# Feed-forward phase: order of the ScalarE passes over each hidden PSUM bank, and the semaphores that pace the ring between TensorE, ScalarE, VectorE and GpSimd

A Trainium2 kernel in raw Bass, reviewed for correctness before it was run.

## The reference

~~~python
import numpy as np
import jax
import jax.numpy as jnp
def _softmax(x, axis=-1):
    return jax.nn.softmax(x, axis=axis)
def _gelu(x):
    return jax.nn.gelu(x, approximate=True)
def _silu(x):
    return jax.nn.silu(x)
def _sigmoid(x):
    return jax.nn.sigmoid(x)
def _layernorm(x, axis=-1, eps=1e-05):
    m = jnp.mean(x, axis=axis, keepdims=True)
    v = jnp.var(x, axis=axis, keepdims=True)
    return (x - m) / jnp.sqrt(v + eps)
def _scatter_add(tgt, idx, src, axis=0):
    return tgt.at[idx].add(src)
def _segment_sum(src, seg, n):
    return jax.ops.segment_sum(src, seg, n)
kernel_name = 'mk_seq_postln_d1_jaxref_r4_7253f3'
def setup_inputs(seed: int=0):
    np.random.seed(seed)
    _w = jnp.asarray
    def _L0_attn_setup():
        import jax, jax.numpy as jnp
        import numpy as np
        B, N, C, H = (4, 2048, 256, 16)
        D = C // H
        EPS = 1e-05
        key = jax.random.key(seed)
        ks = jax.random.split(key, 10)
        s = 1.0 / np.sqrt(C)
        return {'x': jax.random.normal(ks[0], (B, N, C), jnp.float32), 'Wq': jax.random.uniform(ks[1], (C, C), jnp.float32, -s, s), 'bq': jax.random.uniform(ks[2], (C,), jnp.float32, -s, s), 'Wk': jax.random.uniform(ks[3], (C, C), jnp.float32, -s, s), 'bk': jax.random.uniform(ks[4], (C,), jnp.float32, -s, s), 'Wv': jax.random.uniform(ks[5], (C, C), jnp.float32, -s, s), 'bv': jax.random.uniform(ks[6], (C,), jnp.float32, -s, s), 'Wo': jax.random.uniform(ks[7], (C, C), jnp.float32, -s, s), 'bo': jax.random.uniform(ks[8], (C,), jnp.float32, -s, s), 'ln_g': jnp.ones((C,), jnp.float32), 'ln_b': jnp.zeros((C,), jnp.float32)}
    _L0_attn_in = _L0_attn_setup()
    def _L0_ffn_setup():
        import jax, jax.numpy as jnp
        import numpy as np
        LN_EPS = 1e-05
        def layer_norm(x, g, b):
            mu = jnp.mean(x, axis=-1, keepdims=True)
            var = jnp.mean(jnp.square(x - mu), axis=-1, keepdims=True)
            return (x - mu) * jax.lax.rsqrt(var + LN_EPS) * g + b
        def ternary_quant(w):
            scale = 1.0 / jnp.clip(jnp.mean(jnp.abs(w)), 1e-05)
            wq = jnp.clip(jnp.round(w * scale), -1.0, 1.0) / scale
            return w + jax.lax.stop_gradient(wq - w)
        key = jax.random.key(seed)
        ks = jax.random.split(key, 3)
        dim, hidden = (256, 1024)
        B, S = (8, 256)
        x = jax.random.normal(ks[0], (B, S, dim), dtype=jnp.float32)
        w1 = jax.random.normal(ks[1], (hidden, dim), dtype=jnp.float32) * 0.02
        w2 = jax.random.normal(ks[2], (dim, hidden), dtype=jnp.float32) * 0.02
        return {'x': x, 'ln1_g': jnp.ones((dim,), jnp.float32), 'ln1_b': jnp.zeros((dim,), jnp.float32), 'w1': w1, 'b1': jnp.zeros((hidden,), jnp.float32), 'ln2_g': jnp.ones((hidden,), jnp.float32), 'ln2_b': jnp.zeros((hidden,), jnp.float32), 'w2': w2, 'b2': jnp.zeros((dim,), jnp.float32)}
    _L0_ffn_in = _L0_ffn_setup()
    _d = {'L0_attn_x': _L0_attn_in['x'], 'L0_attn_Wq': _L0_attn_in['Wq'], 'L0_attn_bq': _L0_attn_in['bq'], 'L0_attn_Wk': _L0_attn_in['Wk'], 'L0_attn_bk': _L0_attn_in['bk'], 'L0_attn_Wv': _L0_attn_in['Wv'], 'L0_attn_bv': _L0_attn_in['bv'], 'L0_attn_Wo': _L0_attn_in['Wo'], 'L0_attn_bo': _L0_attn_in['bo'], 'L0_attn_ln_g': _L0_attn_in['ln_g'], 'L0_attn_ln_b': _L0_attn_in['ln_b'], 'L0_ffn_ln1_g': _L0_ffn_in['ln1_g'], 'L0_ffn_ln1_b': _L0_ffn_in['ln1_b'], 'L0_ffn_w1': _L0_ffn_in['w1'], 'L0_ffn_b1': _L0_ffn_in['b1'], 'L0_ffn_ln2_g': _L0_ffn_in['ln2_g'], 'L0_ffn_ln2_b': _L0_ffn_in['ln2_b'], 'L0_ffn_w2': _L0_ffn_in['w2'], 'L0_ffn_b2': _L0_ffn_in['b2']}
    _x0 = _d['L0_attn_x']
    _d['L0_attn_x'] = jax.random.normal(jax.random.fold_in(jax.random.key(seed), 1), (8, 1024, 256), dtype=_x0.dtype)
    del _x0
    return _d
def reference(L0_attn_x, L0_attn_Wq, L0_attn_bq, L0_attn_Wk, L0_attn_bk, L0_attn_Wv, L0_attn_bv, L0_attn_Wo, L0_attn_bo, L0_attn_ln_g, L0_attn_ln_b, L0_ffn_ln1_g, L0_ffn_ln1_b, L0_ffn_w1, L0_ffn_b1, L0_ffn_ln2_g, L0_ffn_ln2_b, L0_ffn_w2, L0_ffn_b2):
    def _L0_attn_ref(x, Wq, bq, Wk, bk, Wv, bv, Wo, bo, ln_g, ln_b):
        import jax, jax.numpy as jnp
        import numpy as np
        B, N, C, H = (4, 2048, 256, 16)
        D = C // H
        EPS = 1e-05
        b, n, c = x.shape
        q = x @ Wq.T + bq
        k = x @ Wk.T + bk
        v = x @ Wv.T + bv
        split = lambda z: z.reshape(b, n, H, D).transpose(0, 2, 1, 3)
        q, k, v = (split(q), split(k), split(v))
        q = jax.nn.softmax(q, axis=-1)
        k = jax.nn.softmax(k, axis=-2)
        state = jnp.einsum('bhnd,bhne->bhde', k, v)
        out = jnp.einsum('bhnd,bhde->bhne', q, state)
        out = out.transpose(0, 2, 1, 3).reshape(b, n, c)
        mu = out.mean(-1, keepdims=True)
        var = out.var(-1, keepdims=True)
        out = (out - mu) * jax.lax.rsqrt(var + EPS) * ln_g + ln_b
        return out @ Wo.T + bo
    def _L0_ffn_ref(x, ln1_g, ln1_b, w1, b1, ln2_g, ln2_b, w2, b2):
        import jax, jax.numpy as jnp
        import numpy as np
        LN_EPS = 1e-05
        def layer_norm(x, g, b):
            mu = jnp.mean(x, axis=-1, keepdims=True)
            var = jnp.mean(jnp.square(x - mu), axis=-1, keepdims=True)
            return (x - mu) * jax.lax.rsqrt(var + LN_EPS) * g + b
        def ternary_quant(w):
            scale = 1.0 / jnp.clip(jnp.mean(jnp.abs(w)), 1e-05)
            wq = jnp.clip(jnp.round(w * scale), -1.0, 1.0) / scale
            return w + jax.lax.stop_gradient(wq - w)
        h = layer_norm(x, ln1_g, ln1_b)
        h = jnp.einsum('bsd,hd->bsh', h, ternary_quant(w1)) + b1
        h = jax.nn.gelu(h, approximate=False)
        h = layer_norm(h, ln2_g, ln2_b)
        out = jnp.einsum('bsh,dh->bsd', h, ternary_quant(w2)) + b2
        return out
    x = L0_attn_x
    x = _layernorm(x + _L0_attn_ref(x, L0_attn_Wq, L0_attn_bq, L0_attn_Wk, L0_attn_bk, L0_attn_Wv, L0_attn_bv, L0_attn_Wo, L0_attn_bo, L0_attn_ln_g, L0_attn_ln_b), axis=-1)
    x = _layernorm(x + _L0_ffn_ref(x, L0_ffn_ln1_g, L0_ffn_ln1_b, L0_ffn_w1, L0_ffn_b1, L0_ffn_ln2_g, L0_ffn_ln2_b, L0_ffn_w2, L0_ffn_b2), axis=-1)
    return x
_drawn_inputs = setup_inputs
def setup_inputs(seed=0):
    import zlib
    import numpy as np
    out = dict(_drawn_inputs(seed))
    spreads = {'L0_attn_ln_g': (1.0, 0.2),
     'L0_attn_ln_b': (0.0, 0.1),
     'L0_ffn_ln1_g': (1.0, 0.2),
     'L0_ffn_ln1_b': (0.0, 0.1),
     'L0_ffn_b1': (0.0, 0.1),
     'L0_ffn_ln2_g': (1.0, 0.2),
     'L0_ffn_ln2_b': (0.0, 0.1),
     'L0_ffn_b2': (0.0, 0.1)}
    factors = {'L0_attn_bq': 8.0, 'L0_attn_bk': 8.0}
    for name, (base, spread) in spreads.items():
        noise = np.random.default_rng([zlib.crc32(name.encode()), seed]).standard_normal(out[name].shape)
        drawn = base * np.exp(spread * noise) if base else spread * noise
        out[name] = jnp.asarray(drawn.astype(out[name].dtype))
    for name, factor in factors.items():
        out[name] = (out[name] * factor).astype(out[name].dtype)
    return out
~~~

## The kernel before

This version failed with a data race:

~~~text
PsumBankConflict: PSUM bank conflict (core 0): DVE READ(hps) and the earlier Activation READ(hps) both use PSUM bank 0, partitions 0-31, and nothing orders them: the earlier instruction is Activation instruction #344 and engine DVE is only synchronized with Activation instructions through #343. Two engines may not access one 2048-byte PSUM bank within the same 32-partition quadrant at the same time, reads included and whether or not their bytes overlap (here partitions 0-127 on Activation and 0-127 on DVE): the bank is one single-ported RAM per partition and the hardware does not arbitrate. On trn2 the NEFF runs to completion and NRT reports TRAINIUM_NC_ERROR_TYPE_PSUM_COLLISION (NRT_EXEC_COMPLETED_WITH_ERR, code 1004), a colliding read can return corrupted data and a colliding Activation or DVE write is mostly dropped; measured for every pairing of a PE write, an Activation read or write and a DVE read or write in one block, clean across quadrants and across banks. Order the two with a semaphore wait, or put them on different banks. (neuron-cc's scheduler fences such pairs, in a pass concourse does not run; Tile serializes the accesses to each PSUM bank.)
Prior Instruction I-4389 : ACT Activation out=[dt.float32@ff_sq_set:[[4096, 128], [1, 512]]] in=[dt.float32@hps_set:[[1536, 128], [1, 512]], 0, 1, 0] func=ActivationFunctionType.Square  update:S[ff_sq_ok]++1
[cut]
~~~

Parts that the change does not touch are left out, as marked.

~~~python
from contextlib import ExitStack
import numpy as np
import concourse.bass as bass
from concourse import mybir
F32 = mybir.dt.float32
F32R = mybir.dt.float32r
ALU = mybir.AluOpType
ACT = mybir.ActivationFunctionType
AX_X = mybir.AxisListType.X
P = 128
EPS = 1e-5
ROUNDER = 1.5 * 2.0 ** 23
VEC = {}
_at = 0
for _name, _n in (("bk", 2), ("ln_g", 2), ("ln_b", 2), ("ln1_g", 2), ("ln1_b", 2),
                  ("b1", 8), ("ln2_g", 8), ("ln2_b", 8)):
    VEC[_name] = (_at, _n)
    _at += _n
NVEC = _at
ROW = {"bq": 0, "bv": 1, "bo": 2, "b2": 3}
def wait_for(eng, semaphore, count):
    if not isinstance(count, int) or count > 0:
        eng.wait_ge(semaphore, count)
class Kept:
    def __init__(self, nc, ctx, C, F):
        def sb(name, shape, dt=F32):
            return ctx.enter_context(nc.sbuf_tensor(name, shape, dt))
# ... lines 28 to 31 left out
        T = F * (C // P) // C
# ... lines 33 to 40 left out
def attention_phase(nc, kept, x_tok, x_chan, wq, wk, wv, wo, w1, w2, vecs_d, rows_d, ident_d, mask_d, x1_scratch):
    NB, _, T, C = x_tok.shape
    N = T * P
    CH = C // P
    D = 16
    HEADS = C // D
    PAIRS = T // 2
    GROUP = 4
    NG = T // GROUP
    F = w1.shape[2]
    FC = F // P
    RW = C + P
    assert NB % 2 == 0 and CH == 2 and T == 8
    with ExitStack() as ctx:
        def sb(name, shape, dt=F32):
            return ctx.enter_context(nc.sbuf_tensor(name, shape, dt))
        def sem(name):
            return ctx.enter_context(nc.semaphore(name))
        ring = ctx.enter_context(nc.psum_tensor("ring", [P, 4, 512], F32))
        aps = ctx.enter_context(nc.psum_tensor("aps", [P, 2, 512], F32))
        qps = ctx.enter_context(nc.psum_tensor("qps", [P, 512], F32))
        sps = ctx.enter_context(nc.psum_tensor("sps", [P, 512], F32))
# ... lines 63 to 161 left out
        f_tern_out = [kept.t1.rearrange("p a f -> p (a f)"), kept.t2.rearrange("p a f -> p (a f)")]
        def split3(a_hi, a_lo, b_hi, b_lo):
            return ((a_hi, b_hi), (a_lo, b_hi), (a_hi, b_lo))
        def batches(eng, body):
            for par in range(2):
# ... lines 167 to 300 left out
        def _(act):
# ... lines 302 to 313 left out
            def k_exponent(b, c):
                act.wait_ge(k_bias, CH * b + c + 1)
                wait_for(act, et_tr, PAIRS * b)
                wait_for(act, e_inv, CH * b)
                nc.scalar.activation(ek[:, c], ring[:, 2 * c:2 * c + 2].rearrange("p a n -> p (a n)"),
                                     ACT.Exp, bias=kbias[:, c:c + 1], accum_out=esum[:, c:c + 1]
                                     ).then_inc(k_exp, 1)
# ... lines 321 to 327 left out
            def pt_high(b, n):
                act.wait_ge(pt_tr, PAIRS * b + n + 1)
                g, c = n // CH, n % CH
                nc.scalar.copy(pt_hi[:, c, g * 512:(g + 1) * 512], ring[:, n]).then_inc(pt_hi_ok, 1)
            def et_high(b, n):
                act.wait_ge(et_tr, PAIRS * b + n + 1)
                nc.scalar.copy(et_hi[:, 2 * n:2 * n + 2].rearrange("p t c -> p (t c)"), ring[:, n]
                               ).then_inc(et_hi_ok, 1)
            def squares(b, g):
# ... lines 337 to 341 left out
            def normalise(b, g):
                act.wait_ge(z_fin, 4 * (NG * b + g + 1))
                for t in range(g * GROUP, (g + 1) * GROUP):
                    nc.scalar.activation(z[:, t, 0:C], z[:, t, 0:C], ACT.Identity, bias=nmr[:, t:t + 1],
                                         scale=rsZ[:, t:t + 1]).then_inc(x1_ok, 1)
            def absolute_sums():
                act.wait_ge(f_in, 32)
# ... lines 349 to 409 left out
        def _(dve):
# ... lines 411 to 479 left out
            def k_maximum(b, c):
                dve.wait_ge(k_mm, CH * b + c + 1)
                nc.vector.tensor_reduce(kmx[:, c:c + 1], ring[:, 2 * c:2 * c + 2].rearrange(
                    "p a n -> p (a n)"), AX_X, ALU.max).then_inc(k_max, 1)
                dve.wait_ge(k_max, CH * b + c + 1)
# ... lines 485 to 544 left out
            def pt_low(b, n):
                dve.wait_ge(pt_hi_ok, PAIRS * b + n + 1)
                g, c = n // CH, n % CH
                seg = slice(g * 512, (g + 1) * 512)
                split_lo(pt_lo[:, c, seg], ring[:, n], pt_hi[:, c, seg]).then_inc(pt_lo_ok, 1)
            def et_low(b, n):
                dve.wait_ge(et_hi_ok, PAIRS * b + n + 1)
                split_lo(et_lo[:, 2 * n:2 * n + 2].rearrange("p t c -> p (t c)"), ring[:, n],
                         et_hi[:, 2 * n:2 * n + 2].rearrange("p t c -> p (t c)")).then_inc(et_lo_ok, 1)
            dve.wait_ge(v_in, 32)
# ... lines 555 to 652 left out
        def _(pe):
# ... lines 654 to 707 left out
            def k_product(b, par, m, h):
                n = 0
                for c in range(CH):
                    ms, ns = slice(m * P, (m + 1) * P), slice(h * 512, (h + 1) * 512)
                    for w, a in split3(w_hi[:, 1, c, ms], w_lo[:, 1, c, ms],
                                       xc_hi[:, par, c, ns], xc_lo[:, par, c, ns]):
                        last = nc.tensor.matmul(ring[:, 2 * m + h], w, a, start=(n == 0), stop=(n == 5))
                        n += 1
                if h == 1:
# ... lines 717 to 770 left out
            def q_transposes(b, par, g):
                for c in range(CH):
# ... lines 773 to 775 left out
                    for j in range(GROUP):
                        last = nc.tensor.transpose(ring[:, n, j * P:(j + 1) * P],
                                                   qw[:, par, g * GROUP + j, c * P:(c + 1) * P], ident[:])
                    last.then_inc(pt_tr, 1)
            def e_transposes(b, n):
                pe.wait_ge(pt_lo_ok, PAIRS * b + n + 1)
                for h in range(2):
                    for c in range(CH):
                        t = 2 * n + h
                        last = nc.tensor.transpose(ring[:, n, h * C + c * P:h * C + (c + 1) * P],
                                                   ek[:, c, t * P:(t + 1) * P], ident[:])
                last.then_inc(et_tr, 1)
            def step(b, i, par, has_prev2, has_prev, has_k, has_next, has_next2):
                if has_k:
                    wait_for(pe, et_lo_ok, PAIRS * b)
                    k_product(b, par, 0, 0)
                    k_product(b, par, 0, 1)
                    k_product(b, par, 1, 0)
                else:
                    weight_sums()
                if has_prev:
                    state_product(b - 1)
                if has_k:
                    k_product(b, par, 1, 1)
                if isinstance(b, int) and b == 0:
                    folded_wo_rows()
                if has_next:
                    q_product(b + 1, 1 - par, 0)
                if has_prev:
                    state_transpose(b - 1)
                if has_next:
                    q_product(b + 1, 1 - par, 1)
                if has_prev:
                    state_project(b - 1)
                if has_next:
                    q_product(b + 1, 1 - par, 2)
                    q_product(b + 1, 1 - par, 3)
                for h in range(2):
                    for j in range(2):
                        if has_prev:
                            attend(b - 1, 4 * h + 2 * j, has_next)
                            attend(b - 1, 4 * h + 2 * j + 1, has_next)
                        if h == 1 and has_k:
                            e_transposes(b, j)
                    if has_k:
                        q_transposes(b, par, h)
                if has_k:
                    state_sum(b, 0)
                    e_transposes(b, 2)
                    state_sum(b, 1)
                    e_transposes(b, 3)
                    state_sum(b, 2)
                    state_sum(b, 3)
            batches(pe, step)
            ternary_folds()
def feed_forward_phase(nc, kept, x1_scratch, out):
    NB, _, T, _ = x1_scratch.shape
    FC, C = kept.t2.shape[1:]
    CH = C // P
    F = FC * P
    TB = 4
    TOK = TB * P
    NK = NB * T // TB
    RING = 3
    DEPTH = 4
    LAG = 4
    POOL_SQ = 4
    XB = 4
    assert T == 2 * TB and FC == 2 * LAG
    with ExitStack() as ctx:
        def sb(name, shape, dt=F32):
            return ctx.enter_context(nc.sbuf_tensor("ff_" + name, shape, dt))
        def sem(name):
            return ctx.enter_context(nc.semaphore("ff_" + name))
        hps = ctx.enter_context(nc.psum_tensor("hps", [P, RING, TOK], F32))
        tps = ctx.enter_context(nc.psum_tensor("tps", [P, TOK], F32))
        yps = ctx.enter_context(nc.psum_tensor("yps", [P, TB, 512], F32))
        x1 = sb("x1", [P, XB, TB, C + 1])
        x1c = sb("x1c", [P, 2, TB, C])
        xn = sb("xn", [P, TB, C])
        ht_hi, ht_lo = sb("ht_hi", [P, 2, CH, TOK], F32R), sb("ht_lo", [P, 2, CH, TOK], F32R)
        sq = sb("sq", [P, FC, TOK])
        a_hi, a_lo = sb("a_hi", [P, DEPTH, TOK], F32R), sb("a_lo", [P, DEPTH, TOK], F32R)
        accp, accd = sb("accp", [P, TOK]), sb("accd", [P, TOK])
        z = sb("z", [P, 2, TB, C])
        t1, t2, vecs, ident, wstep, bias1 = kept.t1, kept.t2, kept.vecs, kept.ident, kept.wstep, kept.bias1
        u_row, c_row = kept.ff_u, kept.ff_c
        w2 = sb("w2", [P, FC, C + 2], F32R)
        g_hi = sb("g_hi", [P, FC], F32R)
        flat, g_safe, g_all, g_inv, rho, sig = (sb(n, [P, FC]) for n in
                                                ("flat", "g_safe", "g_all", "g_inv", "rho", "sig"))
        rs1 = sb("rs1", [P, TB])
        bnZ, mvZ, veZ, rsZ = sb("bnZ", [P, TB, 6]), sb("mvZ", [P, TB, 2]), sb("veZ", [P, TB]), sb("rsZ", [P, TB])
        nmr = sb("nmr", [P, TB])
        sums = sb("sums", [P, TB])
        nmu = sb("nmu", [P, TB])
        msq = sb("msq", [P, TB])
        var = sb("var", [P, TB])
        rsH = sb("rsH", [P, TB])
        gain = sb("gain", [P, TB])
        yc = sb("yc", [P, TB, C])
        nhalf = sb("nhalf", [P, TB])
        fence = sb("fence", [P, 1])
        x1_in = [sem(f"x1_in{n}") for n in range(XB)]
        half_ok = sem("half_ok")
        g_step, w2_ok, s_ok = sem("g_step"), sem("w2_ok"), sem("s_ok")
        n_rstd, n_ok = sem("n_rstd"), sem("n_ok")
        x1c_ok = sem("x1c_ok")
        ht_tr, ht_hi_ok, ht_lo_ok = (sem(s) for s in ("ht_tr", "ht_hi_ok", "ht_lo_ok"))
        h_mm, gelu_ok, hi_ok, lo_ok, sq_ok = (sem(s) for s in ("h_mm", "gelu_ok", "hi_ok", "lo_ok", "sq_ok"))
        y_mm = sem("y_mm")
        sum_p, sum_d = sem("sum_p"), sem("sum_d")
        r_tr, r_sum, r_mean, r_sq, r_var, r_eps, r_rstd, r_gain = (
            sem(s) for s in ("r_tr", "r_sum", "r_mean", "r_sq", "r_var", "r_eps", "r_rstd", "r_gain"))
        yc_ok, z_ok, z_stat, z_var, z_eps, z_rstd, z_nmr, o_ok = (
            sem(s) for s in ("yc_ok", "z_ok", "z_stat", "z_var", "z_eps", "z_rstd", "z_nmr", "o_ok"))
        o_out = [sem(f"o_out{n}") for n in range(2)]
        P_ADDS = POOL_SQ - 1
        D_ADDS = FC - POOL_SQ
        def vec(name, c):
            return vecs[:, VEC[name][0] + c:VEC[name][0] + c + 1]
        def ring(k, m):
            return hps[:, (FC * k + m) % RING]
        block = ctx.enter_context(nc.Block())
        @block.sync
        def _(sp):
            def load(k):
                sp.dma_start(x1[:, k % XB], x1_scratch[k // 2, :, (k % 2) * TB:(k % 2 + 1) * TB]
                             ).then_inc(x1_in[k % XB], 16)
            def store(k):
                dst = out[k // 2, :, (k % 2) * TB:(k % 2 + 1) * TB]
                sp.wait_ge(o_ok, TB * (k + 1))
                sp.dma_start(dst, z[:, k % 2]).then_inc(o_out[k % 2], 16)
            for k in range(XB):
                load(k)
            for k in range(NK):
                if k + XB < NK:
                    sp.wait_ge(n_ok, TB * (k + 1))
                    sp.wait_ge(x1c_ok, k + 1)
                    load(k + XB)
                if k >= 2:
                    store(k - 2)
            store(NK - 2)
            store(NK - 1)
            for par in range(2):
                sp.wait_ge(o_out[par], 8 * NK)
        @block.gpsimd
        def _(pool):
            nc.gpsimd.memset(nhalf[:], -0.5).then_inc(half_ok, 1)
            pool.wait_ge(half_ok, 1)
            def norm_rstd(k):
                pool.wait_ge(x1_in[k % XB], 16 * (k // XB + 1))
                wait_for(pool, n_ok, TB * k)
                nc.gpsimd.tensor_tensor(rs1[:], x1[:, k % XB, :, C], nhalf[:], ALU.pow).then_inc(n_rstd, 1)
            def hidden_rstd(k):
                pool.wait_ge(r_eps, k + 1)
                nc.gpsimd.tensor_tensor(rsH[:], var[:], nhalf[:], ALU.pow).then_inc(r_rstd, 1)
            def out_rstd(k):
                pool.wait_ge(z_eps, k + 1)
                wait_for(pool, o_ok, TB * k)
                nc.gpsimd.tensor_tensor(rsZ[:], veZ[:], nhalf[:], ALU.pow).then_inc(z_rstd, 1)
            def keep_residual(k):
                pool.wait_ge(x1_in[k % XB], 16 * (k // XB + 1))
                wait_for(pool, z_ok, TB * (k - 1))
                nc.gpsimd.tensor_tensor(x1c[:, k % 2], x1[:, k % XB, :, 0:C],
                                        c_row[:].rearrange("p (o c) -> p o c", o=1).to_broadcast([P, TB, C]),
                                        ALU.add).then_inc(x1c_ok, 1)
            def square_sum(k, m):
                pool.wait_ge(sq_ok, FC * k + m + 1)
                if m > 1:
                    pool.wait_ge(sum_p, P_ADDS * k + m - 1)
                else:
                    wait_for(pool, sum_d, D_ADDS * k)
                a = sq[:, 0] if m == 1 else accp[:]
                nc.gpsimd.tensor_tensor(accp[:], a, sq[:, m], ALU.add).then_inc(sum_p, 1)
            norm_rstd(0)
            norm_rstd(1)
            for k in range(NK):
                square_sum(k, 1)
                if k >= 2:
                    out_rstd(k - 2)
                square_sum(k, 2)
                if k + 2 < NK:
                    norm_rstd(k + 2)
                square_sum(k, 3)
                keep_residual(k)
                if k >= 1:
                    hidden_rstd(k - 1)
            out_rstd(NK - 2)
            hidden_rstd(NK - 1)
            out_rstd(NK - 1)
        @block.scalar
        def _(act):
            def ht_high(k, c):
                act.wait_ge(ht_tr, CH * k + c + 1)
                nc.scalar.activation(ht_hi[:, k % 2, c], tps[:], ACT.Copy, scale=vec("ln1_g", c)
                                     ).then_inc(ht_hi_ok, 1)
            def gelu(k, m):
                act.wait_ge(h_mm, FC * k + m + 1)
                nc.scalar.activation(ring(k, m), ring(k, m), ACT.Gelu, bias=bias1[:, m:m + 1],
                                     scale=wstep[:, 0:1]).then_inc(gelu_ok, 1)
            def high_and_square(k, m):
                n = FC * k + m
                act.wait_ge(gelu_ok, n + 1)
                wait_for(act, y_mm, n - DEPTH + 1)
                nc.scalar.activation(a_hi[:, m % DEPTH], ring(k, m), ACT.Copy, scale=rho[:, m:m + 1]
                                     ).then_inc(hi_ok, 1)
                if m < POOL_SQ:
                    wait_for(act, sum_p, P_ADDS * (k - 1) + max(m, 1))
                else:
                    wait_for(act, sum_d, D_ADDS * (k - 1) + max(m - POOL_SQ, 1))
                nc.scalar.activation(sq[:, m], ring(k, m), ACT.Square).then_inc(sq_ok, 1)
            for m in range(FC):
                act.wait_ge(g_step, 1)
                nc.scalar.activation(w2[:, m, 0:C], t2[:, m].bitcast(F32), ACT.Copy,
                                     scale=g_hi[:, m:m + 1].bitcast(F32)).then_inc(w2_ok, 1)
            for c in range(CH):
                ht_high(0, c)
            act.wait_ge(g_step, 6)
            for k in range(NK):
                for m in range(FC):
                    gelu(k, m)
                    if m > 0:
                        high_and_square(k, m - 1)
                    elif k > 0:
                        high_and_square(k - 1, FC - 1)
                    if m in (2, 4) and k + 1 < NK:
                        ht_high(k + 1, m // 2 - 1)
            high_and_square(NK - 1, FC - 1)
        @block.vector
        def _(dve):
            def split_gain():
                g = vecs[:, VEC["ln2_g"][0]:VEC["ln2_g"][0] + FC]
                nc.vector.tensor_copy(g_hi[:], g).then_inc(g_step, 1)
                dve.wait_ge(g_step, 1)
                nc.vector.tensor_scalar(flat[:], g_hi[:].bitcast(F32), 0.0, None, ALU.is_equal).then_inc(g_step, 1)
                dve.wait_ge(g_step, 2)
                nc.vector.tensor_tensor(g_safe[:], g_hi[:].bitcast(F32), flat[:], ALU.add).then_inc(g_step, 1)
                nc.vector.tensor_tensor(g_all[:], g, flat[:], ALU.add).then_inc(g_step, 1)
                dve.wait_ge(g_step, 4)
                nc.vector.reciprocal(g_inv[:], g_safe[:]).then_inc(g_step, 1)
                dve.wait_ge(g_step, 5)
                nc.vector.tensor_tensor(rho[:], g_all[:], g_inv[:], ALU.mult).then_inc(g_step, 1)
                dve.wait_ge(g_step, 6)
                nc.vector.reciprocal(flat[:], rho[:]).then_inc(g_step, 1)
                dve.wait_ge(g_step, 7)
                nc.vector.tensor_scalar(sig[:], flat[:], -1.0 / F, None, ALU.mult).then_inc(g_step, 1)
                dve.wait_ge(g_step, 8)
                nc.vector.tensor_copy(w2[:, :, C], sig[:]).then_inc(s_ok, 1)
                dve.wait_ge(s_ok, 1)
                nc.vector.tensor_tensor(w2[:, :, C + 1], sig[:], w2[:, :, C].bitcast(F32), ALU.subtract
                                        ).then_inc(s_ok, 1)
            def norm_apply(k):
                dve.wait_ge(n_rstd, k + 1)
                wait_for(dve, ht_tr, CH * k)
                for t in range(TB):
                    nc.vector.tensor_scalar(xn[:, t], x1[:, k % XB, t, 0:C], rs1[:, t:t + 1], None, ALU.mult
                                            ).then_inc(n_ok, 1)
            def ht_low(k, c):
                dve.wait_ge(ht_hi_ok, CH * k + c + 1)
                nc.vector.scalar_tensor_tensor(
                    out=ht_lo[:, k % 2, c], in0=tps[:], scalar=vec("ln1_g", c),
                    in1=ht_hi[:, k % 2, c].bitcast(F32), op0=ALU.mult, op1=ALU.subtract).then_inc(ht_lo_ok, 1)
            def act_low(k, m):
                dve.wait_ge(hi_ok, FC * k + m + 1)
                nc.vector.scalar_tensor_tensor(
                    out=a_lo[:, m % DEPTH], in0=ring(k, m), scalar=rho[:, m:m + 1],
                    in1=a_hi[:, m % DEPTH].bitcast(F32), op0=ALU.mult, op1=ALU.subtract).then_inc(lo_ok, 1)
            def square_sum(k, m):
                n = D_ADDS * k + m - POOL_SQ
                dve.wait_ge(sq_ok, FC * k + m + 1)
                if m > POOL_SQ + 1:
                    dve.wait_ge(sum_d, n - 1)
                else:
                    wait_for(dve, r_tr, k)
                a = sq[:, POOL_SQ] if m == POOL_SQ + 1 else accd[:]
                nc.vector.tensor_tensor(accd[:], a, sq[:, m], ALU.add).then_inc(sum_d, 1)
            def square_total(k):
                dve.wait_ge(sum_d, D_ADDS * (k + 1) - 1)
                dve.wait_ge(sum_p, P_ADDS * (k + 1))
                nc.vector.tensor_tensor(accd[:], accd[:], accp[:], ALU.add).then_inc(sum_d, 1)
            def centre_y(k):
                dve.wait_ge(y_mm, FC * (k + 1))
                nc.vector.tensor_reduce(nmu[:], yps[:, :, C:C + 2], AX_X, ALU.add).then_inc(r_mean, 1)
                dve.wait_ge(r_mean, k + 1)
                for t in range(TB):
                    nc.vector.scalar_tensor_tensor(
                        out=yc[:, t], in0=u_row[:], scalar=nmu[:, t:t + 1], in1=yps[:, t, 0:C],
                        op0=ALU.mult, op1=ALU.add).then_inc(yc_ok, 1)
                nc.vector.tensor_tensor(msq[:], nmu[:], nmu[:], ALU.mult).then_inc(r_sq, 1)
            def hidden_stats(k):
                dve.wait_ge(r_tr, k + 1)
                nc.vector.tensor_reduce(sums[:], tps[:].rearrange("p (t n) -> p t n", n=P), AX_X, ALU.add
                                        ).then_inc(r_sum, 1)
                dve.wait_ge(r_sum, k + 1)
                dve.wait_ge(r_sq, k + 1)
                nc.vector.scalar_tensor_tensor(out=var[:], in0=sums[:], scalar=1.0 / F, in1=msq[:],
                                               op0=ALU.mult, op1=ALU.subtract).then_inc(r_var, 1)
                dve.wait_ge(r_var, k + 1)
                nc.vector.tensor_scalar(var[:], var[:], 0.0, EPS, ALU.max, ALU.add).then_inc(r_eps, 1)
            def residual(k):
                dve.wait_ge(r_rstd, k + 1)
                nc.vector.tensor_scalar(gain[:], rsH[:], wstep[:, 1:2], None, ALU.mult).then_inc(r_gain, 1)
                dve.wait_ge(r_gain, k + 1)
                dve.wait_ge(yc_ok, TB * (k + 1))
                dve.wait_ge(x1c_ok, k + 1)
                wait_for(dve, o_out[k % 2], 16 * (k // 2))
                for t in range(TB):
                    nc.vector.scalar_tensor_tensor(
                        out=z[:, k % 2, t], in0=yc[:, t], scalar=gain[:, t:t + 1], in1=x1c[:, k % 2, t],
                        op0=ALU.mult, op1=ALU.add).then_inc(z_ok, 1)
            def out_stats(k):
                for t in range(TB):
                    dve.wait_ge(z_ok, TB * k + t + 1)
                    nc.vector.bn_stats(bnZ[:, t], z[:, k % 2, t]).then_inc(z_stat, 1)
                dve.wait_ge(z_stat, TB * (k + 1))
                nc.vector.memset(fence[:], 0.0)
                for t in range(TB):
                    nc.vector.bn_aggr(mvZ[:, t], bnZ[:, t]).then_inc(z_var, 1)
                dve.wait_ge(z_var, TB * (k + 1))
                nc.vector.tensor_scalar(veZ[:], mvZ[:, :, 1], EPS, None, ALU.add).then_inc(z_eps, 1)
            def normalise_out(k):
                dve.wait_ge(z_rstd, k + 1)
                nc.vector.scalar_tensor_tensor(out=nmr[:], in0=mvZ[:, :, 0], scalar=-1.0, in1=rsZ[:],
                                               op0=ALU.mult, op1=ALU.mult).then_inc(z_nmr, 1)
                dve.wait_ge(z_nmr, k + 1)
                for t in range(TB):
                    nc.vector.tensor_scalar(z[:, k % 2, t], z[:, k % 2, t], rsZ[:, t:t + 1], nmr[:, t:t + 1],
                                            ALU.mult, ALU.add).then_inc(o_ok, 1)
            split_gain()
            norm_apply(0)
            for c in range(CH):
                ht_low(0, c)
            norm_apply(1)
            for k in range(NK):
                act_low(k, 0)
                if k >= 1:
                    square_total(k - 1)
                    centre_y(k - 1)
                act_low(k, 1)
                if k + 1 < NK:
                    ht_low(k + 1, 0)
                if k >= 2:
                    normalise_out(k - 2)
                act_low(k, 2)
                act_low(k, 3)
                if k + 1 < NK:
                    ht_low(k + 1, 1)
                act_low(k, 4)
                if k >= 1:
                    hidden_stats(k - 1)
                act_low(k, 5)
                square_sum(k, 5)
                if k + 2 < NK:
                    norm_apply(k + 2)
                act_low(k, 6)
                square_sum(k, 6)
                if k >= 1:
                    residual(k - 1)
                act_low(k, 7)
                square_sum(k, 7)
                if k >= 1:
                    out_stats(k - 1)
            square_total(NK - 1)
            centre_y(NK - 1)
            normalise_out(NK - 2)
            hidden_stats(NK - 1)
            residual(NK - 1)
            out_stats(NK - 1)
            normalise_out(NK - 1)
        @block.tensor
        def _(pe):
            def transposes(k, c):
                pe.wait_ge(n_ok, TB * (k + 1))
                if c > 0:
                    pe.wait_ge(ht_lo_ok, CH * k + c)
                else:
                    wait_for(pe, r_sum, k - 1)
                for t in range(TB):
                    last = nc.tensor.transpose(tps[:, t * P:(t + 1) * P], xn[:, t, c * P:(c + 1) * P], ident[:])
                last.then_inc(ht_tr, 1)
            def sum_transposes(k):
                pe.wait_ge(sum_d, D_ADDS * (k + 1))
                if k + 2 < NK:
                    pe.wait_ge(ht_lo_ok, CH * (k + 3))
                else:
                    pe.wait_ge(ht_lo_ok, CH * NK)
                    wait_for(pe, r_sum, k)
                for t in range(TB):
                    last = nc.tensor.transpose(tps[:, t * P:(t + 1) * P], accd[:, t * P:(t + 1) * P], ident[:])
                last.then_inc(r_tr, 1)
            def first(k, m):
                n = FC * k + m
                if m == 0:
                    pe.wait_ge(ht_hi_ok, CH * (k + 1))
                    pe.wait_ge(ht_lo_ok, CH * (k + 1))
                wait_for(pe, sq_ok, n - RING + 1)
                wait_for(pe, lo_ok, n - RING + 1)
                for c in range(CH):
                    for j, h in enumerate((ht_hi, ht_lo)):
                        mm = nc.tensor.matmul(ring(k, m), t1[:, c, m * P:(m + 1) * P], h[:, k % 2, c],
                                              start=(c == 0 and j == 0), stop=(c == CH - 1 and j == 1))
                mm.then_inc(h_mm, 1)
            def second(k, m):
                pe.wait_ge(hi_ok, FC * k + m + 1)
                pe.wait_ge(lo_ok, FC * k + m + 1)
                for t in range(TB):
                    if m == 0:
                        wait_for(pe, yc_ok, TB * (k - 1) + t + 1)
                    for j, a in enumerate((a_hi, a_lo)):
                        last = nc.tensor.matmul(yps[:, t, 0:C + 2], a[:, m % DEPTH, t * P:(t + 1) * P], w2[:, m],
                                                start=(m == 0 and j == 0), stop=(m == FC - 1 and j == 1))
                last.then_inc(y_mm, 1)
            for c in range(CH):
                transposes(0, c)
            for k in range(NK):
                first(k, 0)
                if k >= 1:
                    second(k - 1, 4)
                first(k, 1)
                if k + 1 < NK:
                    transposes(k + 1, 0)
                if k >= 1:
                    second(k - 1, 5)
                    second(k - 1, 6)
                first(k, 2)
                if k >= 1:
                    second(k - 1, 7)
                first(k, 3)
# ... lines 1205 to 1222 left out
_INS = ["x_tok", "x_chan", "wq", "wk", "wv", "wo", "w1", "w2", "vecs", "rows", "ident", "mask"]
def program(nc, a, out):
    NB, _, T, C = a["x_tok"].shape
    x1 = nc.dram_tensor("x1_scratch", (NB, P, T, C + 1), F32, kind="Internal").ap()
# ... lines 1227 to 1231 left out
def kernel(**inputs):
# ... lines 1233 to 1236 left out
    B, N, C = x.shape
    T = N // P
# ... lines 1239 to 1260 left out
    a = {n: nc.dram_tensor(f"in_{n}_dram", arrays[f"in_{n}_dram"].shape, F32, kind="ExternalInput").ap()
         for n in _INS}
    out = nc.dram_tensor("out_0_dram", (B, P, T, C), F32, kind="ExternalOutput").ap()
# ... lines 1264 to 1267 left out
~~~

## The change

After the GELU, each hidden chunk in the three-bank PSUM ring is read twice by ScalarE (a square for the second layer norm's statistics, a scaled rounded copy for the matmul's high part) and once by VectorE (the low part). The change issues the square first and the rounded copy last, so that `hi_ok`, on which VectorE waits, is raised by ScalarE's final read of the bank. The two engines then take turns on the bank without another semaphore, and the rest of the pipeline keeps its schedule.

~~~diff
--- before.py
+++ after.py
@@ -973,19 +973,19 @@
             def gelu(k, m):
                 act.wait_ge(h_mm, FC * k + m + 1)
                 nc.scalar.activation(ring(k, m), ring(k, m), ACT.Gelu, bias=bias1[:, m:m + 1],
                                      scale=wstep[:, 0:1]).then_inc(gelu_ok, 1)
-            def high_and_square(k, m):
+            def square_and_high(k, m):
                 n = FC * k + m
                 act.wait_ge(gelu_ok, n + 1)
-                wait_for(act, y_mm, n - DEPTH + 1)
-                nc.scalar.activation(a_hi[:, m % DEPTH], ring(k, m), ACT.Copy, scale=rho[:, m:m + 1]
-                                     ).then_inc(hi_ok, 1)
                 if m < POOL_SQ:
                     wait_for(act, sum_p, P_ADDS * (k - 1) + max(m, 1))
                 else:
                     wait_for(act, sum_d, D_ADDS * (k - 1) + max(m - POOL_SQ, 1))
                 nc.scalar.activation(sq[:, m], ring(k, m), ACT.Square).then_inc(sq_ok, 1)
+                wait_for(act, y_mm, n - DEPTH + 1)
+                nc.scalar.activation(a_hi[:, m % DEPTH], ring(k, m), ACT.Copy, scale=rho[:, m:m + 1]
+                                     ).then_inc(hi_ok, 1)
             for m in range(FC):
                 act.wait_ge(g_step, 1)
                 nc.scalar.activation(w2[:, m, 0:C], t2[:, m].bitcast(F32), ACT.Copy,
                                      scale=g_hi[:, m:m + 1].bitcast(F32)).then_inc(w2_ok, 1)
@@ -995,14 +995,14 @@
             for k in range(NK):
                 for m in range(FC):
                     gelu(k, m)
                     if m > 0:
-                        high_and_square(k, m - 1)
+                        square_and_high(k, m - 1)
                     elif k > 0:
-                        high_and_square(k - 1, FC - 1)
+                        square_and_high(k - 1, FC - 1)
                     if m in (2, 4) and k + 1 < NK:
                         ht_high(k + 1, m // 2 - 1)
-            high_and_square(NK - 1, FC - 1)
+            square_and_high(NK - 1, FC - 1)
         @block.vector
         def _(dve):
             def split_gain():
                 g = vecs[:, VEC["ln2_g"][0]:VEC["ln2_g"][0] + FC]
~~~

## The check

The check is the build for the chip, then a run in the instruction-level simulator with its race detector on. The run must end, and the outputs must be finite and agree with the reference within bounds. The ways it can end:

A. it passes
B. a data race: two accesses to the same memory (SBUF, PSUM or DRAM) that nothing orders, a PSUM bank conflict among them
C. a semaphore race: a wait that different increments can meet, or an increment or clear that is not ordered with a wait and can change what the wait sees
D. deadlock or hang: instructions wait on each other for ever, whether the build finds the cycle, the simulator stops, or the run times out
E. NaN or inf turns up in an output or on the way
F. wrong values: finite, but they differ from the reference by more than the check allows
G. a read of memory that was never written or still holds another tile's data, or an access out of bounds
H. the build refuses the kernel: no space, an operand or instruction that the hardware rules do not allow, or a check of the builder such as low-precision accumulation
I. the chip stops the program with an error

## The review, before the run

**The reported conflict.** `act_low(k, m)` waits on `hi_ok >= FC*k+m+1`. ScalarE now runs gelu(n), Square(n), Copy(n) on bank n % 3, and Copy raises `hi_ok`. Square is therefore finished before VectorE reads the bank. This satisfies the Trainium skill's PSUM page, which forbids two engines on one bank and quadrant at once, reads included.

**Reuse of the bank.** `first(n+3)` waits `sq_ok >= n+1` and `lo_ok >= n+1`. `sq_ok` no longer covers Copy(n). `lo_ok` does, because act_low(n) waited for `hi_ok`. gelu(n+3) follows through `h_mm`. Safe.

**New waits in front of `hi_ok`.** On trip 0 the `sum_p` and `sum_d` counts are zero or below (for example 3·(−1)+3 = 0), so there is no wait. On trip 1 they are 1, 1, 2, 3 for each engine. All of these are met by trip-0 adds that come earlier in the Pool and VectorE streams. No new cycle.

**Other buffers, trip 0.**
- `a_hi` slots: Copy waits `y_mm >= n-3`. Safe.
- `xn`: norm_apply waits `ht_tr >= CH*k`. Safe.
- `tps`: ht_low follows `ht_hi_ok`. transposes(1,0) follows first(0,0), which waited `ht_lo_ok >= 2`. Safe.
- `w2` and `rho`: covered by `g_step`, and by `hi_ok` and `lo_ok` through in-order engines. Safe.
- `yps`: one bank per t, released by `yc_ok`. Safe.

**Progress on trip 1: the doubtful place.** `tps` is a single bank shared by the normalised-input transposes and the sum transposes. `transposes(k, 0)` has `wait_for(pe, r_sum, k - 1)`.

NB = 8 and T = 8, so NK = 16. In PE step k = 1, after first(1,1), transposes(2,0) needs `r_sum >= 1`. The only increment of `r_sum` is in `hidden_stats`, and the first is hidden_stats(0). Three routes lead from there back to transposes(2,0):

1. hidden_stats(0) waits `r_tr >= 1`, which sum_transposes(0) raises. That one waits `ht_lo_ok >= CH*3 = 6`, which is ht_low(2,1). ht_low(2,1) needs transposes(2,1), which itself needs ht_low(2,0) and so transposes(2,0).
2. In VectorE's step 1, ht_low(2,0) stands before hidden_stats(0). ht_low(2,0) needs ht_high(2,0), hence `ht_tr >= 5`, hence transposes(2,0).
3. centre_y(0) also stands before hidden_stats(0), and it waits `y_mm >= 8`. second(0,5), second(0,6) and second(0,7) follow transposes(2,0) in the PE stream.

The left-out PE lines cannot break the cycle, since every edge is in code shown.

The bound looks one too high. In step K−1, the last sum already in `tps` is K−3, whose hidden_stats brings `r_sum` to K−2. The other branch of sum_transposes agrees: for the trips with no further input transposes it waits `r_sum >= k`, which is K−2 for K = k+2.

State at the stop:
- PE waits at transposes(2,0) for `r_sum >= 1`.
- VectorE waits at centre_y(0) with `y_mm` at 5.
- ScalarE waits at gelu(1,2) for `h_mm >= 11`, because first(1,2) is behind the transpose.
- Pool waits at square_sum(1,1) for `sq_ok >= 10`, with 9 reached.
- SP waits for `x1c_ok >= 2`.

Nothing is left to run. The earlier version reported its race at the first `act_low`, in trip 0, so it never got as far as this wait. Transposes(1,0) has a count of 0 and does not wait, so trip 0 runs through.

**Numerics and build.** The operands and dtypes of Square and Copy are unchanged, and both still read the GELU output. No value changes.

Least trust: `wait_for(pe, r_sum, k - 1)` in `transposes`.

Chances: A 4%, B 4%, C 1%, D 88%, E 0.5%, F 1%, G 0.5%, H 0.5%, I 0.5%.
Forecast: D.

## The result

The version deadlocked.

~~~text
DeadlockException: Deadlock detected!
simulate(): machine quiescent with 26 timeline(s) still parked — deadlock:
  core 0 I-3976: parked on SemWait { wait: SyncWait { sync_type: semaphore, id: 201, ant_name: Some("ff_x1c_ok"), wait_mode: sem_ge_imm, wait_value: Some(2), wait_reg: None }, receive_overhead_ns: 0 }
  core 0 I-4064: parked on SemWait { wait: SyncWait { sync_type: semaphore, id: 209, ant_name: Some("ff_sq_ok"), wait_mode: sem_ge_imm, wait_value: Some(10), wait_reg: None }, receive_overhead_ns: 8 }
  core 0 I-4441: parked on SemWait { wait: SyncWait { sync_type: semaphore, id: 205, ant_name: Some("ff_h_mm"), wait_mode: sem_ge_imm, wait_value: Some(11), wait_reg: None }, receive_overhead_ns: 8 }
  core 0 I-4443: parked on DeviceAcquire { device: Engine { engine: Activation, component: WAIT_STAGE }, role: OTHER, parts: DeviceParts { mask: 65535, mode: 0 } }
  core 0 I-5402: parked on SemWait { wait: SyncWait { sync_type: semaphore, id: 210, ant_name: Some("ff_y_mm"), wait_mode: sem_ge_imm, wait_value: Some(8), wait_reg: None }, receive_overhead_ns: 7 }
  core 0 I-5404: parked on DeviceAcquire { device: Engine { engine: DVE, component: WAIT_STAGE }, role: OTHER, parts: DeviceParts { mask: 65535, mode: 0 } }
  core 0 I-5405: parked on DeviceAcquire { device: Engine { engine: DVE, component: WAIT_STAGE }, role: OTHER, parts: DeviceParts { mask: 65535, mode: 0 } }
  core 0 I-5406: parked on DeviceAcquire { device: Engine { engine: DVE, component: WAIT_STAGE }, role: OTHER, parts: DeviceParts { mask: 65535, mode: 0 } }
  core 0 I-5407: parked on DeviceAcquire { device: Engine { engine: DVE, component: WAIT_STAGE }, role: OTHER, parts: DeviceParts { mask: 65535, mode: 0 } }
  core 0 I-5408: parked on DeviceAcquire { device: Engine { engine: DVE, component: WAIT_STAGE }, role: OTHER, parts: DeviceParts { mask: 65535, mode: 0 } }
  core 0 I-5410: parked on DeviceAcquire { device: Engine { engine: DVE, component: WAIT_STAGE }, role: OTHER, parts: DeviceParts { mask: 65535, mode: 0 } }
  core 0 I-5412: parked on DeviceAcquire { device: Engine { engine: DVE, component: WAIT_STAGE }, role: OTHER, parts: DeviceParts { mask: 65535, mode: 0 } }
  core 0 I-5414: parked on DeviceAcquire { device: Engine { engine: DVE, component: WAIT_STAGE }, role: OTHER, parts: DeviceParts { mask: 65535, mode: 0 } }
  core 0 I-5422: parked on DeviceAcquire { device: Engine { engine: DVE, component: ISSUE_QUEUE }, role: OTHER, parts: DeviceParts { mask: 65535, mode: 0 } }
  core 0 I-6855: parked on DeviceAcqu
~~~

## The repair

A later version passed the same check. Against the failing version:

~~~diff
--- before.py
+++ after.py
@@ -1144,19 +1144,19 @@
             out_stats(NK - 1)
             normalise_out(NK - 1)
         @block.tensor
         def _(pe):
             def transposes(k, c):
                 pe.wait_ge(n_ok, TB * (k + 1))
                 if c > 0:
                     pe.wait_ge(ht_lo_ok, CH * k + c)
                 else:
-                    wait_for(pe, r_sum, k - 1)
+                    wait_for(pe, r_sum, k - 2)
                 for t in range(TB):
                     last = nc.tensor.transpose(tps[:, t * P:(t + 1) * P], xn[:, t, c * P:(c + 1) * P], ident[:])
                 last.then_inc(ht_tr, 1)
             def sum_transposes(k):
                 pe.wait_ge(sum_d, D_ADDS * (k + 1))
                 if k + 2 < NK:
                     pe.wait_ge(ht_lo_ok, CH * (k + 3))
                 else:
                     pe.wait_ge(ht_lo_ok, CH * NK)
~~~

## Why

The fault is one count in the TensorE block: `wait_for(pe, r_sum, k - 1)` in `transposes`, reached when `c` is 0. The change does not touch that line. It was there before, and the earlier run stopped on the bank conflict.

**What the wait is for.** `tps` is one bank. It holds the transposed input chunks and also the output of `sum_transposes`, which `hidden_stats` reduces before raising `r_sum`. `transposes(K, 0)` runs in trip K−1 and overwrites the bank. `hidden_stats(k - 1)` runs in VectorE's trip k, and `sum_transposes(k-1)` waits for both `ht_low` calls of k+1. So the newest sum in `tps` when `transposes(K, 0)` comes up is K−3. Its reader brings `r_sum` to K−2. The written count K−1 asks for the sum of K−2, which is produced only after `transposes(K, 0)`.

**Order of events.** `transposes(0, 0)` and `transposes(1, 0)` get −1 and 0, so `wait_for` emits nothing. TensorE's trip 1 begins `first(1,0)`, `second(0,4)`, `first(1,1)`, `transposes(2,0)`, then `second(0,5)`, `second(0,6)`, `first(1,2)`, `second(0,7)`. The waiter is `transposes(2,0)`, which needs `r_sum` at 1.

The only code shown that raises `r_sum` is `hidden_stats`, first as `hidden_stats(0)` in VectorE's trip 1. Ahead of it in that stream stands `centre_y(0)`, which waits `y_mm` at 8. Five `second` calls precede the transpose (the first four must lie in the lines left out), and the last three stand behind it. TensorE waits for VectorE, and VectorE waits for TensorE. `hidden_stats(0)` also needs `sum_transposes(0)`, which waits `ht_lo_ok` at 6 and so needs `transposes(2, 0)` too.

**The message.** Each wait value in it, taken with the order of the engine streams, points to one place:
- `ff_y_mm` 8 is `centre_y(0)`.
- `ff_h_mm` 11 is `gelu(1, 2)`. Only 8 + 2 `first` calls precede the transpose.
- `ff_sq_ok` 10 is GpSimd's `square_sum(1, 1)`. ScalarE issued nine squares before `gelu(1, 2)`.
- `ff_x1c_ok` 2 is SyncE's trip 1. `keep_residual(1)` is behind that square sum.

The VectorE and ScalarE entries parked on `WAIT_STAGE` and `ISSUE_QUEUE` are queued instructions and explain nothing further.

**The repair.** Its single changed line is `wait_for(pe, r_sum, k - 2)`. For `transposes(2, 0)` the count is 0, so no wait is emitted. `transposes(3, 0)`, in trip 2, waits for 1, which VectorE raises in trip 1.

This is a cure and does not drop needed protection. A count of K−2 says exactly that the last sum written to the bank before the overwrite, that of K−3, has been reduced. The `ht_low` readers of `tps` are covered by `first(k, 0)`, which waits `ht_lo_ok` at `CH * (k + 1)` earlier in the same trip. The repaired version passed with the race detector on.

The reordering of `square_and_high` has no part in the deadlock. It is kept in the version that passed, so it stands as the cure for the bank conflict.

**Not settled.** The printed message is cut before a TensorE semaphore wait appears, so the `r_sum` wait is inferred from the code, the other four values and the one-line repair. Whether the version with the bank conflict would also have hung with its race detector off is not shown by any run here. The code says it would.

## On a chip

The hang would occur on the chip as well, though no chip run is shown. The cycle is in the semaphore counts and the order of each engine's stream, and the Trainium skill's page on debugging hangs names an unsatisfiable set of semaphore waits as a usual cause of a kernel-level hang, ending in an execute timeout.

## The review in hindsight

The forecast was right, and so was the line given the least trust. The deciding step was to put a number into `wait_for(pe, r_sum, k - 1)` for the first trip where it emits a wait. The review then placed the only raiser, `hidden_stats(0)`, in VectorE's stream behind `centre_y(0)`, and that call's missing `y_mm` counts behind the transpose in TensorE's stream. The review did not stop at the edited ScalarE function, whose own waits it found safe.

The four semaphore waits it predicted for VectorE, ScalarE, GpSimd and SyncE all appear in the message with the same values. It also derived the right bound, K−2, which the repair uses.

One statement was broader than its check. The waits placed in front of `hi_ok` were worked out for trips 0 and 1 only. That did not affect the result.

## What to carry to other kernels

When a change cures a fault that stopped a run early, every wait beyond that point is still untested, so count those too, in unchanged code as well. For a wait whose count depends on the trip, such as k−1, start at the first trip where the count becomes positive: find the instruction that raises the semaphore that far, and check that neither it nor anything ahead of it in its engine's stream needs, directly or through another engine, something behind the waiter. For a buffer that two kinds of write share, both issued by one engine as here, find for each kind the last write before the overwrite in that engine's stream, and check that the counts waited for cover the readers of each.
